# A change to a kernel

A Trainium2 kernel in raw Bass. Each change is traced through the code before it is run; then its result is given, and at the end why.

## The inputs

From the reference program:

~~~python
kernel_name = 'mk_decoder_preln_d1_seqx_r2_47ac77'
~~~

The reference program's inputs, by name, type and shape:

~~~text
x: float32 [16, 224, 512]
ctx_1024: float32 [16, 750, 512]
mask_1x1xSxS2_fk1: float32 [1, 1, 224, 750]
L0_attn_norm_w: float32 [512]
L0_attn_W_in: float32 [512, 2048]
L0_attn_conv_w: float32 [1024, 4]
L0_attn_conv_b: float32 [1024]
L0_attn_W_x: float32 [1024, 96]
L0_attn_W_dt: float32 [64, 1024]
L0_attn_b_dt: float32 [1024]
L0_attn_A_log: float32 [1024, 16]
L0_attn_D: float32 [1024]
L0_attn_W_out: float32 [1024, 512]
L0_xattn_Wq: float32 [512, 512]
L0_xattn_bq: float32 [512]
L0_xattn_Wk: float32 [512, 512]
L0_xattn_bk: float32 [512]
L0_xattn_Wv: float32 [512, 512]
L0_xattn_bv: float32 [512]
L0_xattn_Wo: float32 [512, 512]
L0_xattn_bo: float32 [512]
L0_ffn_w1: float32 [2048, 512]
L0_ffn_b1: float32 [2048]
L0_ffn_w2: float32 [512, 2048]
L0_ffn_b2: float32 [512]
~~~

## The kernel

This version passes the check below. Parts that the changes do not touch are left out, as marked.

~~~python
from contextlib import ExitStack
import numpy as np
import concourse.bass as bass
from concourse import mybir
P = 128
F32 = mybir.dt.float32
F32R = mybir.dt.float32r
ALU = mybir.AluOpType
ACT = mybir.ActivationFunctionType
AX_X = mybir.AxisListType.X
BANK = 512
EPS = 1e-5
# ... lines 13 to 54 left out
class Early:
    def __init__(self, mem, L, D, DI, R, N, KEYS, F, KC=125):
        TT, KD, M, FT = L // 2, D // P, DI // P, F // P
# ... lines 58 to 76 left out
        for name, shape, at, dtype in (
            ("x_0", [P, 4, D], place["keys0"], F32), ("x_1", [P, 4, D], place["hT"], F32),
            ("x_2", [P, 4, D], place["hT"] + 4 * row, F32), ("rows", [P, 4, D], place["v0"], F32),
            ("rowsT_hi", [P, KD, 4 * P], place["wq"], F32R), ("rowsT_lo", [P, KD, 4 * P], place["xt0"], F32R),
            *((f"{name}_w2_{i}", [P, D], at, dtype) for name, dtype in (("raw", F32), ("sign", F32R))
              for i, at in enumerate((place["keys0"] + 4 * row, place["v0"] + 4 * row, place["v0"] + 5 * row))),
# ... lines 83 to 95 left out
def mamba_phase(nc, t, x1_dram, bc_dram, du_dram, k_dram, v_dram, wsum, ident, shared, early):
    B, L, D = t["x"].shape
# ... lines 98 to 100 left out
    M = DI // P
# ... lines 102 to 110 left out
    PAIRS = M // 2
    SLOTS = G4 * M
# ... lines 113 to 119 left out
    KC = 125
    CHUNKS = t["ctxT"].shape[2] // KC
# ... lines 122 to 124 left out
    UNITS = 2 * CHUNKS
    OUTS = len(shared.kv_out)
    LAST = M - 2
# ... lines 128 to 131 left out
    with ExitStack() as stack:
# ... lines 133 to 167 left out
        S = mem.semaphores(
# ... lines 169 to 173 left out
            "tap", "conv", "z", "xs", "zs", "xd_ps", "xd", "bc", "dt_ps", "log_part", "square", "part",
# ... lines 175 to 185 left out
        def spaced(first, step):
            return [first + step * pair for pair in range(PAIRS)]
        FIRST = {
            "row_stats": [-65], "squares": [-60], "guess": [-58], "gains": [-54], "h": [-53], "hT": [-51], "keep_hT": [-50],
# ... lines 190 to 194 left out
        SECOND = {
            "load": [-20], "row_stats": [-16], "squares": [-15], "guess": [-14], "gains": [-13], "h": [-12], "hT": [-11],
            "keep_hT": [-10], "load_x": [-7, 1, 3, 5], "load_z": [-6, 2, 4, 6], "x": spaced(0, 2), "tap": spaced(1, 2),
# ... lines 198 to 201 left out
        LATER = {
            "load": [-68], "row_stats": [-64], "squares": [-60], "guess": [-58], "gains": [-54], "h": [-53], "hT": [-51],
            "keep_hT": [-50], "load_x": spaced(-52, 4), "load_z": spaced(-50, 4), "x": spaced(-49, 4), "tap": spaced(-48, 4),
# ... lines 205 to 220 left out
        for n, slot in enumerate(kv_slot):
# ... lines 222 to 225 left out
        bank_of = {}
        def products(g):
            return (G4 - 1) * (g // G4) + g % G4
        def in_unit(b, name, pair):
            if b == 0:
                return pair + (PAIRS if name == "z" else 0)
            return 2 * (PAIRS * b + pair) + (name == "z")
        of_unit = {in_unit(b, name, pair): (name, PAIRS * b + pair)
                   for b in range(B) for name in ("x", "z") for pair in range(PAIRS)}
        def rows(buffer):
            return buffer[:, 0:CHUNK].rearrange("p (q l) -> p q l", q=Q)
        def pair_of_tiles(name, b, pair):
            return work[:, bank_of[name, b, pair], 0:2 * L].rearrange("p (j l) -> p j l", j=2)
        def tensor_program():
            freed = [None] * BANKS
            turn = [0]
            def take_bank(unit, sem, value):
                bank = bank_of[unit] = turn[0] % BANKS
                turn[0] += 1
                if freed[bank] is not None:
                    pe.wait_ge(*freed[bank])
                freed[bank] = (S[sem], value)
                return bank
# ... lines 249 to 258 left out
            def transpose_h(b):
                pe.wait_ge(S["h"], 2 * (b + 1))
                for half in range(2):
                    bank = take_bank(("hT", b, half), "hT", 2 * b + half + 1)
                    for k in range(2 * half, 2 * half + 2):
                        for i in range(2):
                            col = (k % 2) * L + i * TT
                            mm = pe.transpose(work[:, bank, col:col + TT], h[:, i, k * P:(k + 1) * P],
                                              ident[0:TT, 0:TT])
                    mm.then_inc(S["hT_ps"], 1)
            def project(b, name, pair):
# ... lines 270 to 272 left out
                bank = take_bank((name, b, pair), "z" if name == "z" else "conv", PAIRS * b + pair + 1)
# ... lines 274 to 279 left out
            def x_dbl(b):
                bank = take_bank(("xd", b, 0), "bc", b + 1)
# ... lines 282 to 286 left out
            def dt_raw(b, pair):
                bank = take_bank(("dt", b, pair), "part", PAIRS * b + pair + 1)
# ... lines 289 to 294 left out
            def out_proj(b, i):
                bank = take_bank(("o", b, i), "sum", 2 * b + i + 1)
                pe.wait_ge(S["gated"], b + 1)
                if b == 0:
                    pe.wait_ge(S["w_out_in"], 16)
                for m in range(M):
                    if b == B - 1 and m == LAST:
                        pe.wait_ge(S["gated"], B + 1)
                    mm = pe.matmul(work[0:TT, bank, :], yT[b % 2][:, m, i * TT:(i + 1) * TT], w_out[:, m, :],
                                   start=(m == 0), stop=(m == M - 1))
                mm.then_inc(S["o_ps"], 1)
# ... lines 306 to 313 left out
            def project_kv(n):
                chunk, side, half = n // 4, n % 2, n % 4 // 2
                bank = take_bank(("kv", n), "kv", n + 1)
# ... lines 317 to 332 left out
            for slot in slots:
# ... lines 334 to 345 left out
                for b in range(B):
                    if slot - b * SLOTS in O_SLOTS:
                        out_proj(b, O_SLOTS.index(slot - b * SLOTS))
# ... lines 349 to 352 left out
        def scalar_program():
# ... lines 354 to 384 left out
            def keep_hT(b):
                if b:
                    act.wait_ge(S["z_ps"], PAIRS * b)
                for half in range(2):
                    act.wait_ge(S["hT_ps"], 2 * b + half + 1)
                    for j in range(2):
                        k = 2 * half + j
                        e = act.activation(hT[:, k, :], work[:, bank_of["hT", b, half], j * L:(j + 1) * L],
                                           ACT.Copy, scale=norm_w[:, k:k + 1])
                    e.then_inc(S["hT"], 1)
            def keep_kv(n):
                out, bank = kv_out[n % OUTS], bank_of["kv", n]
# ... lines 397 to 407 left out
            def last_tap(b, pair):
                bank = bank_of["x", b, pair]
                act.wait_ge(S["x_ps"], PAIRS * b + pair + 1)
# ... lines 411 to 417 left out
            def keep_z(b, pair):
                bank = bank_of["z", b, pair]
                act.wait_ge(S["z_ps"], PAIRS * b + pair + 1)
# ... lines 421 to 425 left out
            def silus_x(b):
                act.wait_ge(S["conv"], PAIRS * (b + 1))
# ... lines 428 to 432 left out
            def silus_z(b):
                act.wait_ge(S["z"], PAIRS * (b + 1))
# ... lines 435 to 437 left out
            def keep_xd(b):
                bank = bank_of["xd", b, 0]
                act.wait_ge(S["xd_ps"], b + 1)
                if b:
                    act.wait_ge(S["dt_ps"], PAIRS * b)
# ... lines 443 to 445 left out
            def softplus_parts(b, pair):
                n = PAIRS * b + pair
# ... lines 448 to 458 left out
            def softplus_log(b, pair):
                n = PAIRS * b + pair
                cols = slice(2 * pair, 2 * pair + 2)
                act.wait_ge(S["part"], n + 1)
# ... lines 463 to 474 left out
            def wait_for_room():
                for name, value in (("xd_ps", B), ("dt_ps", PAIRS * B), ("hT_ps", 2 * B), ("z_ps", PAIRS * B), ("dt", B),
                                    ("u", B), ("part", PAIRS * B), ("gated", B - 1), ("du_out", 16 * B),
# ... lines 478 to 509 left out
            for slot in slots:
# ... lines 511 to 528 left out
                for b, _ in due(slot, "keep_hT"):
                    keep_hT(b)
# ... lines 531 to 552 left out
        def vector_program():
# ... lines 554 to 564 left out
            def older_taps(b, pair):
                bank = bank_of["x", b, pair]
                dve.wait_ge(S["tap"], PAIRS * b + pair + 1)
# ... lines 568 to 578 left out
            def softplus_series(b, pair):
                cols = slice(2 * pair, 2 * pair + 2)
                series = pair_of_tiles("dt", b, pair)
                dve.wait_ge(S["square"], PAIRS * b + pair + 1)
# ... lines 583 to 585 left out
                dve.scalar_tensor_tensor(
                    out=dt[:, cols, :], in0=series, scalar=LOG1P_SMALL * (LOG1P_SMALL ** 2 / 3 - LOG1P_SMALL / 2 + 1),
                    in1=dt[:, cols, :], op0=ALU.min, op1=ALU.add).then_inc(S["part"], 1)
# ... lines 589 to 603 left out
            def add_y(turn_of):
                b, pair = turn_of // PAIRS, turn_of % PAIRS
# ... lines 606 to 610 left out
            def add_residual(b, i):
                bank = bank_of["o", b, i]
                dve.wait_ge(S["o_ps"], 2 * b + i + 1)
                dve.wait_ge(S["res"], b + 1)
                dve.tensor_tensor(xt[b % XS][:, i, :], xt[b % XS][:, i, :], work[0:TT, bank, :],
                                  ALU.add).then_inc(S["sum"], 1)
# ... lines 617 to 641 left out
            for slot in slots:
# ... lines 643 to 659 left out
                for b in range(B):
                    at = slot - b * SLOTS
                    if at - 3 in O_SLOTS:
                        add_residual(b, O_SLOTS.index(at - 3))
# ... lines 664 to 666 left out
        def gpsimd_program():
# ... lines 668 to 701 left out
            def softplus_sum(b):
                pool.wait_ge(S["part"], PAIRS * (b + 1))
                pool.wait_ge(S["log_part"], PAIRS * (b + 1))
# ... lines 705 to 710 left out
            def gate(b):
                pool.wait_ge(S["y"], PAIRS * (b + 1))
                pool.wait_ge(S["zs"], 2 * (b + 1))
                pool.tensor_tensor(yT[b % 2][:], yT[b % 2][:], zs[b % ZS][:], ALU.mult).then_inc(S["gated"], 1)
            def gate_last(tiles, pairs):
                b = B - 1
                pool.wait_ge(S["y"], PAIRS * b + pairs)
# ... lines 718 to 727 left out
            for slot in range(slots[0], ALL + 50):
# ... lines 729 to 743 left out
                if slot == ALL - 1:
                    gate_last(slice(0, LAST), PAIRS - 1)
                if slot == ALL + 4:
                    gate_last(slice(LAST, M), PAIRS)
                    rsqrt_of_next()
        def sync_program():
# ... lines 750 to 797 left out
            def load_ctx(chunk):
                if chunk >= 2:
                    sp.wait_ge(S["kv_ps"], 4 * (chunk - 1))
                b, first = chunk // (CHUNKS // 2), chunk % (CHUNKS // 2) * WIDE
# ... lines 802 to 816 left out
            for slot in slots:
# ... lines 818 to 832 left out
                for n in kept_at.get(slot - 1, ()):
                    store_kv(n)
                    if n % 4 == 3 and n // 4 + 2 < CHUNKS // 2 * B:
# ... lines 836 to 857 left out
def attention_phase(nc, t, x1_dram, x2_dram, k_dram, v_dram, mv_dram, mv2, row_mv, wsum, ident, shared, early, sps):
    B, D, KEYS = t["ctxT"].shape
# ... lines 860 to 862 left out
    HEADS = 16
    DH = D // HEADS
    GROUP = P // DH
    GROUPS = HEADS // GROUP
    SLOTS = HEADS
    KC = 125
    CHUNKS = KEYS // KC
    HALF = KEYS // 2
    PAIRS = CHUNKS // 2
    SCALE = float(DH) ** -0.5
    N_ALL = B * SLOTS
    assert KC * CHUNKS == KEYS and CHUNKS % 2 == 0 and 2 * L <= BANK
    pe, act, dve, pool, sp = nc.tensor, nc.scalar, nc.vector, nc.gpsimd, nc.sync
    with ExitStack() as stack:
        mem = Memory(nc, stack, "b_")
        wq, wo, bq, mask, ln, hT = (early[name] for name in ("wq", "wo", "bq", "mask", "ln", "hT"))
        bv = mem.sbuf("bv", [P, KD])
        bv_wide = mem.sbuf("bv_wide", [P, KD, TT])
        bo = mem.sbuf("bo", [P, D])
        stats1, mv1, var_eps, guess, tmp, rstd = (early[n] for n in ("stats", "mv", "var_eps", "guess", "tmp", "rstd"))
        keys = [early["keys0"], mem.sbuf("keys1", [P, GROUPS, KEYS])]
        q32 = [mem.sbuf(f"q32_{i}", [P, L]) for i in range(2)]
        v = [early["v0"], mem.sbuf("v1", [KC, CHUNKS, D])]
        xt = [early["xt0"], mem.sbuf("xt1", [TT, 2, D])]
        stats = mem.sbuf("stats", [TT, 2, 6])
        sc = [*(mem.sbuf(f"sc{i}", [TT, GROUP, KEYS]) for i in range(2)),
              mem.inside("sc2", [TT, GROUP, KEYS], shared.scores)]
        half_min = mem.sbuf("half_min", [TT, 2, GROUP])
        nmax = mem.sbuf("nmax", [TT, 3, GROUP])
        esum = mem.sbuf("esum", [TT, 2, HEADS])
        rsum = mem.sbuf("rsum", [TT, 2, GROUP])
        rwide = mem.sbuf("rwide", [TT, 2, GROUP, DH])
        pT = [mem.sbuf(f"pT{i}", [KC, 2, GROUP * CHUNKS, TT]) for i in range(2)]
        rb = mem.sbuf("rb", [P, L])
        oT = [mem.sbuf(f"oT{i}", [P, GROUPS, L]) for i in range(2)]
        x2_var, x2_guess, x2_tmp = (mem.sbuf(name, [TT, 2]) for name in ("x2_var", "x2_guess", "x2_tmp"))
        alpha2 = mem.sbuf("alpha2", [P, KD])
        diag = mem.sbuf("diag", [P, KD, P])
        ones = mem.sbuf("ones", [P, P])
        last_w2 = mem.arena("last_w2", [P, D])
        raw_w2 = [*(early[f"raw_w2_{i}"] for i in range(3)), mem.inside("raw_w2_3", [P, D], last_w2)]
        s2 = [*(early[f"sign_w2_{i}"] for i in range(3)), mem.inside("sign_w2_3", [P, D], last_w2, F32R)]
        alpha1, alpha2_row, b1, b2 = (early[name] for name in ("alpha1", "alpha2_row", "b1", "b2"))
        rows_in, rows, rowsT = early["x_0"], early["rows"], (early["rowsT_hi"], early["rowsT_lo"])
        F = t["w1"].shape[0]
# ... lines 908 to 914 stand in the diff
        ups = mem.psum("ups", [P, 2, BANK])
        S = mem.semaphores(
            "bv_in", "bo_in", "w1_in", "k0", "k1",
            "xin0", "xin1", "xout0", "xout1", "stats1", "row_var", "row_log", "row_guess", "rstd",
            "ln", "res", "unit", "hT", "q32", "v0", "v1", "bv", "bo",
            "s_ps", "ttr", "nmax", "exp", "t_ps", "pt_act", "pt_dve",
            "rwide", "rb", "pv", "oT", "x2", "x2_read", "stats", "stats_out", "dve_step", "pool_step",
            "x2_var", "x2_log", "x2_guess", "x2_rstd", "biases", "const", "alpha2", "alpha2_row", "s1", "mv_in0", "mv_in1",
            "rows_in", "w2_in", "w2", "rows", "rows_hi", "rows_lo", "f_ps")
        slots = range(-6, B * SLOTS + SLOTS // 2 + 4)
        unit_of, bank_of = {}, {}
        def buffer_of(block):
            return block % 3 if block < THREE else (block - THREE) % 2
        def used_by(block):
            return next((n for n in range(block - 1, -1, -1) if buffer_of(n) == buffer_of(block)), None)
        def loads(b):
            return b // 2 + b % 2
        def pairs_of(tile):
            return tile // PAIRS, tile % PAIRS
        def place(m, pair):
            first = m % 2 * 2 * CHUNKS + 4 * pair
            return pT[m // GROUP % 2][:, m // 2 % 2, first:first + 4, :]
        def transposed(tile):
            return tps[0:KC, tile % 2, 0:4 * TT].rearrange("p (c l) -> p c l", c=4)
        def tensor_program():
            freed = [None, None]
            count = [0]
            def take_bank(unit, sem, value):
                bank = bank_of[unit] = count[0] % 2
                count[0] += 1
                if freed[bank] is not None:
                    pe.wait_ge(*freed[bank])
                freed[bank] = (S[sem], value)
                return bank
# ... lines 949 to 952 left out
            def transpose_h(b, part):
                bank = take_bank(("hT", b, part), "hT", 2 * (b - 1) + part + 1)
                pe.wait_ge(S["ln"], b)
                for k2 in range(2):
                    for i in range(2):
                        mm = pe.transpose(ups[:, bank, k2 * L + i * TT:k2 * L + (i + 1) * TT],
                                          ln[:, i, (2 * part + k2) * P:(2 * part + k2 + 1) * P], ident[0:TT, 0:TT])
                signal(("hT", b, part), mm)
            def value_bias():
                bank = take_bank("bv", "bo", 1)
# ... lines 963 to 967 left out
            def project_q(b, g):
                G = b * GROUPS + g
                bank = take_bank(("q", G, 0), "q32", G + 1)
                if b:
                    pe.wait_ge(S["hT"], 2 * b)
                for k in range(KD):
                    mm = pe.matmul(ups[:, bank, 0:L], wq[:, k, g * P:(g + 1) * P], hT[:, k, :],
                                   start=(k == 0), stop=(k == KD - 1))
                signal(("q", G, 0), mm)
            def scores(n):
                G, i, half = n // GROUP, n // 2 % 2, n % 2
                b, g = G // GROUPS, G % GROUPS
                if b:
                    pe.wait_ge(S[f"k{b % 2}"], 16 * loads(b))
                pe.wait_ge(S["q32"], G + 1)
                if n:
                    pe.wait_ge(S["ttr"], GROUP * n)
                for j in range(GROUP):
                    rows = slice(j * DH, (j + 1) * DH)
                    mm = pe.matmul(sps[0:TT, j, 0:HALF], q32[G % 2][rows, i * TT:(i + 1) * TT],
                                   keys[b % 2][rows, g, half * HALF:(half + 1) * HALF], start=True, stop=True)
                mm.then_inc(S["s_ps"], 1)
            def transpose_p(m, pair):
                tile = m * PAIRS + pair
                pe.wait_ge(S["exp"], 2 * m + (1 if pair == 0 else 2))
                if tile >= 2:
                    n, before = pairs_of(tile - 2)
                    if before == 1:
                        pe.wait_ge(S["pt_dve"], n + 1)
                    else:
                        pe.wait_ge(S["pt_act"], 2 * n + before // 2 + 1)
                for c in range(4):
                    head, chunk = divmod(4 * pair + c, CHUNKS)
                    mm = pe.transpose(tps[0:KC, tile % 2, c * TT:(c + 1) * TT],
                                      sc[buffer_of(m // 2)][:, 2 * (m % 2) + head, chunk * KC:(chunk + 1) * KC],
                                      ident[0:TT, 0:TT])
                mm.then_inc(S["t_ps"], 1)
            def spread_sums(G):
                bank = take_bank(("r", G, 0), "rb", G + 1)
                pe.wait_ge(S["rwide"], G + 1)
                for i in range(2):
# ... lines 1009 to 1027 stand in the diff
                for g in range(GROUPS):
                    mm = pe.matmul(ups[0:TT, bank, :], oT[b % 2][:, g, i * TT:(i + 1) * TT], wo[:, g, :],
                                   start=(g == 0), stop=(g == GROUPS - 1))
                signal(("o", b, i), mm)
            def spread_alpha():
                bank = take_bank("alpha", "alpha2_row", 1)
                pe.wait_ge(S["const"], KD + 1)
                for k in range(KD):
                    mm = pe.matmul(ups[:, bank, k * P:(k + 1) * P], ones[:], diag[:, k, :], start=True, stop=True)
                signal("alpha", mm)
            def transpose_rows(k):
                bank = take_bank(("rows", k), "rows_lo", k + 1)
                pe.wait_ge(S["rows"], 1)
                for i in range(4):
                    mm = pe.transpose(ups[:, bank, i * P:(i + 1) * P], rows[:, i, k * P:(k + 1) * P], ident[:])
                signal(("rows", k), mm)
            def hidden(f):
                pe.wait_ge(S["s1"], KD)
                pe.wait_ge(S["rows_lo"], KD)
                pe.wait_ge(S["ttr"], GROUP * N_ALL)
                for k in range(KD):
                    for part in range(2):
                        mm = pe.matmul(sps[:, f, 0:T], shared.s1[:, k, f * P:(f + 1) * P], rowsT[part][:, k, :],
                                       start=(k == 0 and part == 0), stop=(k == KD - 1 and part == 1))
                mm.then_inc(S["f_ps"], 1)
            for slot in slots:
                before = 3 <= slot <= N_ALL + 2
                if slot == 3:
                    value_bias()
                if slot == 8:
                    spread_alpha()
# ... lines 1059 to 1086 stand in the diff
                hidden(f)
            pe.wait_ge(S["f_ps"], 3)
        def scalar_program():
            def keep_hT(b, part):
                act.wait_ge(S["unit"], unit_of["hT", b, part])
                act.wait_ge(S["unit"], unit_of["q", b * GROUPS - 1, 0])
                act.activation(hT[:, 2 * part:2 * part + 2, :],
                               ups[:, bank_of["hT", b, part], 0:2 * L].rearrange("p (k l) -> p k l", k=2),
                               ACT.Copy).then_inc(S["hT"], 1)
            def guess_rsqrt(b):
                act.wait_ge(S["row_var"], b)
                act.activation(guess[:], var_eps[:], ACT.Ln).then_inc(S["row_log"], 1)
                act.wait_ge(S["row_log"], b)
                act.activation(guess[:], guess[:], ACT.Exp, scale=-0.5).then_inc(S["row_guess"], 1)
            def keep_q(G):
                g = G % GROUPS
                act.wait_ge(S["unit"], unit_of["q", G, 0])
                if G >= 2:
                    act.wait_ge(S["s_ps"], GROUP * (G - 1))
                act.activation(q32[G % 2][:], ups[:, bank_of["q", G, 0], 0:L], ACT.Identity, bias=bq[:, g:g + 1],
                               scale=SCALE).then_inc(S["q32"], 1)
            def exponential(n):
                block, j = n // GROUP, n % GROUP
                G = block // 2
                head = G % GROUPS * GROUP + j
                act.wait_ge(S["nmax"], block + 1)
                if G >= GROUPS:
                    act.wait_ge(S["rwide"], G - GROUPS + 1)
                scores = sc[buffer_of(block)][:, j, :]
                act.activation(scores, scores, ACT.Exp, scale=-1.0, bias=nmax[:, block % 3, j:j + 1],
                               accum_out=esum[:, block % 2, head:head + 1]).then_inc(S["exp"], 1)
            def keep_pT(m, pair):
                tile = m * PAIRS + pair
                act.wait_ge(S["t_ps"], tile + 1)
                if m >= 2 * GROUP:
                    act.wait_ge(S["pv"], m // GROUP - 1)
                act.activation(place(m, pair), transposed(tile), ACT.Copy).then_inc(S["pt_act"], 1)
            def keep_sums(G):
                act.wait_ge(S["unit"], unit_of["r", G, 0])
                if G:
                    act.wait_ge(S["oT"], G)
                act.activation(rb[:], ups[:, bank_of["r", G, 0], 0:L], ACT.Copy).then_inc(S["rb"], 1)
            def sign_w1(k, loaded):
                act.wait_ge(S["w1_in"], 16 * loaded)
                act.activation(shared.s1[:, k, :], shared.raw_1[:, k, :], ACT.Sign).then_inc(S["s1"], 1)
            def sign_w2(i):
                act.wait_ge(S["w2_in"], 16 * 4)
                act.activation(s2[i][:], raw_w2[i][:], ACT.Sign).then_inc(S["w2"], 1)
            def guess_rsqrt_x2(b):
                act.wait_ge(S["x2_var"], b + 1)
                act.activation(x2_guess[:], x2_var[:], ACT.Ln).then_inc(S["x2_log"], 1)
                act.wait_ge(S["x2_log"], b + 1)
                act.activation(x2_guess[:], x2_guess[:], ACT.Exp, scale=-0.5).then_inc(S["x2_guess"], 1)
            def keep_rows(k):
                act.wait_ge(S["unit"], unit_of["rows", k])
                act.wait_ge(S["unit"], unit_of["q", B * GROUPS - 1, 0])
                act.activation(rowsT[0][:, k, :], ups[:, bank_of["rows", k], :], ACT.Copy).then_inc(S["rows_hi"], 1)
            for slot in slots:
                before = 3 <= slot <= N_ALL + 2
                if slot - 3 * SLOTS in range(2):
                    sign_w1(2 + slot - 3 * SLOTS, 1)
                if slot - LAST - 14 in range(2):
# ... lines 1149 to 1180 stand in the diff
        def vector_program(steps):
            def stats_of_x1(b):
                dve.wait_ge(S[f"xin{b % 2}"], 16 * loads(b))
                for i in range(2):
                    steps.after(dve.bn_stats(stats1[:, i, :], xt[b % 2][:, i, :]))
                steps.settle()
                if b >= 2:
                    dve.wait_ge(S["ln"], b - 1)
                    dve.wait_ge(S["row_var"], b - 1)
                for i in range(2):
                    e = dve.bn_aggr(mv1[:, i, :], stats1[:, i, :])
                e.then_inc(S["stats1"], 1)
            def normalise(b):
                dve.wait_ge(S["stats1"], b)
                dve.wait_ge(S["rstd"], b)
                if b >= 2:
                    dve.wait_ge(S["unit"], unit_of["hT", b - 1, 1])
                for i in range(2):
                    e = dve.tensor_scalar(ln[:, i, :], xt[b % 2][:, i, :], mv1[:, i, 0:1], rstd[:, i:i + 1],
                                          ALU.subtract, ALU.mult)
                e.then_inc(S["ln"], 1)
            def widen_bv():
                dve.wait_ge(S["bv_in"], 16)
                dve.tensor_copy(bv_wide[:], bv[:].unsqueeze(2).broadcast_to([P, KD, TT])).then_inc(S["bv"], 1)
            def fold_bv():
                dve.wait_ge(S["unit"], unit_of["bv"])
                dve.wait_ge(S["bo_in"], 16)
                dve.tensor_tensor(bo[0:TT, :], bo[0:TT, :], ups[0:TT, bank_of["bv"], :], ALU.add).then_inc(S["bo"], 1)
            def negate_and_mask(n):
                block, half = n // 2, n % 2
                cols = slice(half * HALF, (half + 1) * HALF)
                dve.wait_ge(S["s_ps"], n + 1)
                if half == 0 and block:
                    dve.wait_ge(S["nmax"], block)
                if half == 0 and block >= 3:
                    dve.wait_ge(S["t_ps"], 2 * PAIRS * (used_by(block) + 1))
                for j in range(GROUP):
# ... lines 1218 to 1221 left out
                if half:
                    dve.wait_ge(S["ttr"], GROUP * (n + 1))
                    dve.tensor_tensor(nmax[:, block % 3, :], half_min[:, 0, :], half_min[:, 1, :],
                                      ALU.min).then_inc(S["nmax"], 1)
            def keep_pT(m):
                tile = m * PAIRS + 1
                dve.wait_ge(S["t_ps"], tile + 1)
                if m >= 2 * GROUP:
                    dve.wait_ge(S["pv"], m // GROUP - 1)
                dve.tensor_copy(place(m, 1), transposed(tile)).then_inc(S["pt_dve"], 1)
            def invert_sums(b, g):
                G = b * GROUPS + g
                dve.wait_ge(S["exp"], 2 * GROUP * (G + 1))
                if G:
                    dve.wait_ge(S["unit"], unit_of["r", G - 1, 0])
                steps.after(dve.reciprocal(rsum[:], esum[:, :, g * GROUP:(g + 1) * GROUP]))
                steps.settle()
                for i in range(2):
                    e = dve.tensor_copy(rwide[:, i], rsum[:, i, :].unsqueeze(2).broadcast_to([TT, GROUP, DH]))
                e.then_inc(S["rwide"], 1)
            def scale_o(b, g):
                G = b * GROUPS + g
                dve.wait_ge(S["pv"], G + 1)
                dve.wait_ge(S["rb"], G + 1)
                if b >= 2:
                    dve.wait_ge(S["unit"], unit_of["o", b - 2, 1])
                dve.tensor_tensor(oT[b % 2][:, g, :], ups[:, bank_of["pv", G, 0], 0:L], rb[:],
                                  ALU.mult).then_inc(S["oT"], 1)
            def add_residual(b, i):
                dve.wait_ge(S["unit"], unit_of["o", b, i])
                dve.wait_ge(S["res"], b + 1)
                dve.tensor_tensor(xt[b % 2][:, i, :], xt[b % 2][:, i, :], ups[0:TT, bank_of["o", b, i], :],
                                  ALU.add).then_inc(S["x2"], 1)
# ... lines 1255 to 1258 left out
                for i in range(2):
                    e = dve.bn_stats(stats[:, i, :], xt[b % 2][:, i, :])
                e.then_inc(S["x2_read"], 1)
                dve.wait_ge(S["x2_read"], b + 1)
                for i in range(2):
                    e = dve.bn_aggr(mv2[:, 2 * b + i, :], stats[:, i, :])
                e.then_inc(S["stats"], 1)
            def scales():
                dve.tensor_scalar(alpha1[:], wsum[:, 0:FT], 1.0 / D, None, ALU.mult)
                dve.tensor_reduce(alpha2[:], wsum[:, FT:].rearrange("p (r c) -> p r c", c=F // D), AX_X,
                                  ALU.add).then_inc(S["alpha2"], 1)
                dve.wait_ge(S["alpha2"], 1)
                for k in range(KD):
                    dve.tensor_scalar(diag[:, k, :], ident[:], alpha2[:, k:k + 1], 1.0 / F, ALU.mult,
                                      ALU.mult).then_inc(S["const"], 1)
                dve.memset(ones[:], 1.0).then_inc(S["const"], 1)
            def keep_alpha():
                dve.wait_ge(S["unit"], unit_of["alpha"])
                dve.tensor_copy(alpha2_row[:], ups[:, bank_of["alpha"], 0:D]).then_inc(S["alpha2_row"], 1)
            def normalise_rows():
                dve.wait_ge(S["rows_in"], 16)
                dve.wait_ge(S["mv_in0"], 16)
                dve.wait_ge(S["pv"], GROUPS * (B - 1))
                for i in range(4):
                    e = dve.tensor_scalar(rows[:, i, :], rows_in[:, i, :], row_mv[:, i, 0:1], row_mv[:, i, 1:2],
                                          ALU.subtract, ALU.mult)
                e.then_inc(S["rows"], 1)
            def split_rows(k):
                dve.wait_ge(S["rows_hi"], k + 1)
                dve.wait_ge(S["unit"], unit_of["hT", B - 1, 1])
                dve.wait_ge(S["xout0"], 16 * (B // 2))
                dve.tensor_tensor(rowsT[1][:, k, :], ups[:, bank_of["rows", k], :], rowsT[0][:, k, :].bitcast(F32),
                                  ALU.subtract).then_inc(S["rows_lo"], 1)
            for slot in slots:
                before = 3 <= slot <= N_ALL + 2
                if slot == 2:
                    widen_bv()
                if slot == 6:
                    scales()
                if slot == 9:
                    keep_alpha()
                if slot == 5:
# ... lines 1301 to 1308 stand in the diff
                    at = slot - b * SLOTS
                    if at == -6 and b:
                        stats_of_x1(b)
                    if at == -5 and b:
                        normalise(b)
                    if 6 <= at < 6 + SLOTS and (at - 6) % 4 == 0:
                        invert_sums(b, (at - 6) // 4)
                    if at == SLOTS + 8:
                        row_stats(b)
                if before:
# ... lines 1319 to 1328 stand in the diff
                    split_rows(ROWS_AT.index(slot))
        def gpsimd_program():
            steps = Steps(pool, S["pool_step"])
            def rsqrt_of_rows(b):
                pool.wait_ge(S["stats1"], b)
                if b >= 2:
                    pool.wait_ge(S["row_guess"], b - 1)
                pool.tensor_scalar(var_eps[:], mv1[:, :, 1], EPS, None, ALU.add).then_inc(S["row_var"], 1)
                pool.wait_ge(S["row_guess"], b)
                pool.wait_ge(S["row_var"], b)
                if b >= 2:
                    pool.wait_ge(S["ln"], b - 1)
                newton_rsqrt(steps, rstd[:], guess[:], var_eps[:], tmp[:]).then_inc(S["rstd"], 1)
            def rsqrt_of_x2(b):
                pool.wait_ge(S["stats"], b + 1)
                if b:
                    pool.wait_ge(S["x2_guess"], b)
                pool.tensor_scalar(x2_var[:], mv2[:, 2 * b:2 * b + 2, 1], EPS, None, ALU.add).then_inc(S["x2_var"], 1)
                pool.wait_ge(S["x2_guess"], b + 1)
                pool.wait_ge(S["x2_var"], b + 1)
                newton_rsqrt(steps, mv2[:, 2 * b:2 * b + 2, 1], x2_guess[:], x2_var[:], x2_tmp[:]).then_inc(S["x2_rstd"], 1)
            def add_bo(b):
                if b:
                    pool.wait_ge(S["ln"], b)
                else:
                    pool.wait_ge(S["bo"], 1)
                for i in range(2):
                    e = pool.tensor_tensor(xt[b % 2][:, i, :], xt[b % 2][:, i, :], bo[0:TT, :], ALU.add)
                e.then_inc(S["res"], 1)
            for slot in slots:
                for b in range(B):
                    at = slot - b * SLOTS
                    if at == -6 and b:
                        rsqrt_of_rows(b)
# ... lines 1363 to 1366 left out
        def sync_program():
# ... lines 1368 to 1383 left out
            def load_v(b):
                if b >= 2:
                    sp.wait_ge(S["pv"], GROUPS * (b - 1))
                sp.dma_start(v[b % 2][:], v_dram[b].rearrange("(c p) d -> p c d", p=KC)).then_inc(S[f"v{b % 2}"], 16)
            def load_w1(half):
                if half == 0:
                    sp.wait_ge(S["t_ps"], 2 * PAIRS * THREE)
# ... lines 1391 to 1402 left out
            def load_w2():
                sp.wait_ge(S["pv"], GROUPS * (B - 1))
                for i in range(4):
                    sp.dma_start(raw_w2[i][:], t["w2T"][i * P:(i + 1) * P, :]).then_inc(S["w2_in"], 16)
            ready = (B - 1) * L // P
            for slot in slots:
                if slot == 2 * SLOTS:
                    load_w1(1)
                if slot == LAST + 9:
                    load_w1(0)
                if slot == LAST - SLOTS:
                    load_mv(0, 4, "mv_in0")
                if slot == LAST + 4:
                    load_rows()
                    load_w2()
                if slot == LAST + 12:
                    load_mv(4, ready, "mv_in1")
# ... lines 1420 to 1444 left out
def ffn_phase(nc, t, x2_dram, mv_dram, out, row_mv, ident, shared, early, first_s2, stored, sps):
    B, L, D = x2_dram.shape
# ... lines 1447 to 1455 left out
    with ExitStack() as stack:
# ... lines 1457 to 1472 left out
        S = mem.semaphores(
            *(f"w2_{a}" for a in range(1, KD)), "xin0", "xin1", "xin2", "xout0", "xout1", "xout2", "mv_in", "sign", "ln", "res", "h_ps", "h_hi", "h_lo", "f_ps", "gelu", "g_hi", "g_lo", "o_ps", "o_tile", "prod", "sum", "sum_dve")
# ... lines 1475 to 1480 left out
        ready = (B - 1) * L // P
        def tensor_program():
            def transpose_h(c, k):
                pe.wait_ge(S["ln"], c)
                if (c - 1) * KD + k:
                    pe.wait_ge(S["h_lo"], (c - 1) * KD + k)
                for i in range(TILES):
                    mm = pe.transpose(tps[:, i * P:(i + 1) * P], ln[:, i, k * P:(k + 1) * P], ident[:])
                mm.then_inc(S["h_ps"], 1)
            def hidden(n):
# ... lines 1491 to 1495 left out
                for k in range(KD):
                    for part in range(2):
                        mm = pe.matmul(fps[:, n % 3, 0:T], s1[:, k, f * P:(f + 1) * P], hT[c % 2][part][:, k, :],
                                       start=(k == 0 and part == 0), stop=(k == KD - 1 and part == 1))
                mm.then_inc(S["f_ps"], 1)
            def second(n):
# ... lines 1502 to 1505 left out
                for i in range(TILES):
                    if f == 0 and c:
                        pe.wait_ge(S["prod"], TILES * (c - 1) + i + 1)
                    for part in range(2):
                        mm = pe.matmul(ops[:, i, :], gT[n % (LAG + 1)][part][:, i * P:(i + 1) * P], s2[f],
                                       start=(f == 0 and part == 0), stop=(f == FT - 1 and part == 1))
# ... lines 1512 to 1515 left out
            def last_second():
                pe.wait_ge(S["g_lo"], ALL)
                for i in range(TILES):
                    for n in range(ALL - LAG, ALL):
                        for part in range(2):
                            mm = pe.matmul(ops[:, i, :], gT[n % (LAG + 1)][part][:, i * P:(i + 1) * P], s2[n % FT],
                                           start=False, stop=(n == ALL - 1 and part == 1))
# ... lines 1523 to 1534 left out
        def loads(c):
            return c // 3 + (c % 3 > 0)
# ... lines 1537 to 1571 left out
        def vector_program():
            def normalise(c):
                dve.wait_ge(S[f"xin{c % 3}"], 16 * loads(c))
# ... lines 1575 to 1642 left out
        def sync_program():
# ... lines 1644 to 1650 left out
            def load_mv():
                sp.wait_ge(stored["stats_out"], 16 * B)
                sp.dma_start(row_mv[:, ready:, :], mv_dram.rearrange("b l c -> (b l) c").rearrange("(n p) c -> p n c", p=P)
                             [:, ready:, :]).then_inc(S["mv_in"], 16)
# ... lines 1655 to 1686 left out
    B, L, D = t["x"].shape
# ... lines 1688 to 1735 left out
~~~

## The check

Each version is built for the chip and then run in the instruction-level simulator with its race detector on. The run must end, and the outputs must be finite and agree with the reference within bounds. A version can fail by a data race, a semaphore race, a deadlock, NaN or inf, wrong values, a read of memory that it has not written, or a refusal by the build. The simulator fills memory that was never written with NaN and refuses most reads of bytes that still belong to an earlier tile.

## Change 1, to the kernel above

~~~diff
--- before.py
+++ after.py
@@ -908,7 +908,8 @@
         FT = F // P
         T = 4 * P
         LAST = (B - 1) * SLOTS
-        ROWS_AT = (LAST + 12, LAST + 13, LAST + 16, LAST + 17)
+        ROWS_AT = (LAST + 13, LAST + 14, LAST + 17, LAST + 18)
+        Q_AT = (-2, 1, 5, 9)
         THREE = LAST // 2 + 3
         assert THREE % 3 == 0 and (GROUP * KEYS <= 2 * F)
         tps = mem.psum("tps", [P, 2, BANK])
@@ -1009,19 +1010,22 @@
                     mm = pe.matmul(ups[:, bank, i * TT:(i + 1) * TT], rwide[:, i].rearrange("p j d -> p (j d)"),
                                    ident[0:TT, 0:TT], start=True, stop=True)
                 signal(("r", G, 0), mm)
-            def weigh_v(b, g):
+            def weigh_v(b, g, part):
                 G = b * GROUPS + g
-                bank = take_bank(("pv", G, 0), "oT", G + 1)
-                pe.wait_ge(S["pt_act"], 2 * GROUP * (G + 1))
-                pe.wait_ge(S["pt_dve"], GROUP * (G + 1))
-                if b:
-                    pe.wait_ge(S[f"v{b % 2}"], 16 * loads(b))
-                for c in range(CHUNKS):
+                if part == 0:
+                    take_bank(("pv", G, 0), "oT", G + 1)
+                    pe.wait_ge(S["pt_act"], 2 * GROUP * (G + 1))
+                    pe.wait_ge(S["pt_dve"], GROUP * (G + 1))
+                    if b:
+                        pe.wait_ge(S[f"v{b % 2}"], 16 * loads(b))
+                bank = bank_of["pv", G, 0]
+                for c in range(part * CHUNKS // 2, (part + 1) * CHUNKS // 2):
                     for j in range(GROUP):
                         mm = pe.matmul(ups[j * DH:(j + 1) * DH, bank, 0:L],
                                        v[b % 2][:, c, (g * GROUP + j) * DH:(g * GROUP + j + 1) * DH],
                                        pT[G % 2][:, :, j * CHUNKS + c, :], start=(c == 0), stop=(c == CHUNKS - 1))
-                mm.then_inc(S["pv"], 1)
+                if part:
+                    mm.then_inc(S["pv"], 1)
             def out_proj(b, i):
                 bank = take_bank(("o", b, i), "x2", 2 * b + i + 1)
                 pe.wait_ge(S["oT"], GROUPS * (b + 1))
@@ -1059,28 +1063,24 @@
                 if 0 <= slot < N_ALL:
                     scores(slot)
                 if before:
-                    transpose_p(slot - 3, 0)
+                    for pair in range(PAIRS):
+                        transpose_p(slot - 3, pair)
                 for b in range(B):
                     at = slot - b * SLOTS
-                    if -3 <= at < -3 + SLOTS and (at + 3) % 4 == 0:
-                        project_q(b, (at + 3) // 4)
-                    if 7 <= at < 7 + SLOTS and (at - 7) % 4 == 0:
-                        weigh_v(b, (at - 7) // 4)
-                if before:
-                    transpose_p(slot - 3, 1)
+                    if at in Q_AT:
+                        project_q(b, Q_AT.index(at))
+                    if at == -3 and b:
+                        transpose_h(b, 0)
+                        transpose_h(b, 1)
+                    if at - SLOTS - 6 in range(2):
+                        out_proj(b, at - SLOTS - 6)
                 for b in range(B):
                     at = slot - b * SLOTS
-                    if at == -4 and b:
-                        transpose_h(b, 0)
-                        transpose_h(b, 1)
-                    if 7 <= at < 7 + SLOTS and (at - 7) % 4 == 0:
-                        spread_sums(b * GROUPS + (at - 7) // 4)
-                    if at == SLOTS + 4:
-                        out_proj(b, 0)
-                    if at == SLOTS + 6:
-                        out_proj(b, 1)
-                if before:
-                    transpose_p(slot - 3, 2)
+                    for part in range(2):
+                        if 7 <= at - part < 7 + SLOTS and (at - part - 7) % 4 == 0:
+                            weigh_v(b, (at - part - 7) // 4, part)
+                    if 8 <= at < 8 + SLOTS and (at - 8) % 4 == 0:
+                        spread_sums(b * GROUPS + (at - 8) // 4)
                 if slot in ROWS_AT:
                     transpose_rows(ROWS_AT.index(slot))
             for f in range(3):
@@ -1149,32 +1149,30 @@
                     sign_w1(slot - LAST - 14, 2)
                 if slot - LAST - 10 in range(4):
                     sign_w2(slot - LAST - 10)
-                ready = 1 <= slot <= N_ALL
+                ready = 2 <= slot <= N_ALL + 1
+                for b in range(B):
+                    at = slot - b * SLOTS
+                    if at - 1 in Q_AT:
+                        keep_q(b * GROUPS + Q_AT.index(at - 1))
+                    if at == -2 and b:
+                        keep_hT(b, 0)
+                        keep_hT(b, 1)
+                    if 9 <= at < 9 + SLOTS and (at - 9) % 4 == 0:
+                        keep_sums(b * GROUPS + (at - 9) // 4)
+                if ready:
+                    exponential(2 * slot - 4)
                 if before:
                     keep_pT(slot - 3, 0)
-                if ready and slot % 2 == 0:
-                    exponential(2 * slot - 2)
-                for b in range(B):
-                    at = slot - b * SLOTS
-                    if -3 <= at < -3 + SLOTS and (at + 3) % 4 == 0:
-                        keep_q(b * GROUPS + (at + 3) // 4)
                 for b in range(B):
                     at = slot - b * SLOTS
                     if at == -5 and b:
                         guess_rsqrt(b)
-                    if at == -4 and b:
-                        keep_hT(b, 0)
-                        keep_hT(b, 1)
-                    if 7 <= at < 7 + SLOTS and (at - 7) % 4 == 0:
-                        keep_sums(b * GROUPS + (at - 7) // 4)
                     if at == SLOTS + 9:
                         guess_rsqrt_x2(b)
                 if ready:
-                    exponential(2 * slot - 1 - slot % 2)
+                    exponential(2 * slot - 3)
                 if before:
                     keep_pT(slot - 3, 2)
-                if ready and slot % 2:
-                    exponential(2 * slot - 1)
                 if slot in ROWS_AT:
                     keep_rows(ROWS_AT.index(slot))
             act.preload_act_table_set("gelu_and_others")
@@ -1301,8 +1299,8 @@
                     fold_bv()
                 for b in range(B):
                     at = slot - b * SLOTS
-                    if 8 <= at < 8 + SLOTS and (at - 8) % 4 == 0:
-                        scale_o(b, (at - 8) // 4)
+                    if 9 <= at < 9 + SLOTS and (at - 9) % 4 == 0:
+                        scale_o(b, (at - 9) // 4)
                 if 0 <= slot < N_ALL:
                     negate_and_mask(slot)
                 for b in range(B):
@@ -1319,10 +1317,8 @@
                     keep_pT(slot - 3)
                 for b in range(B):
                     at = slot - b * SLOTS
-                    if at == SLOTS + 4:
-                        add_residual(b, 0)
-                    if at == SLOTS + 6:
-                        add_residual(b, 1)
+                    if at - SLOTS - 6 in range(2):
+                        add_residual(b, at - SLOTS - 6)
                 if slot == LAST + 10:
                     normalise_rows()
                 if slot in ROWS_AT:
~~~

### Trace

1. The diff, in order.
- Constants: `ROWS_AT` moves one slot later; `Q_AT = (-2, 1, 5, 9)` is new.
- PE `weigh_v`: split over `part` 0 and 1. The bank is taken in part 0 (`ups`, two banks), and `pv` is incremented in part 1.
- PE slot loop: three `transpose_p` calls together (`tps`, `t_ps`); `project_q` by `Q_AT`; `transpose_h` at -3; `out_proj` at SLOTS+6 and +7; `weigh_v` parts at 7+4g and 8+4g; `spread_sums` at 8+4g.
- ACT loop: `keep_q` one slot after its projection, `keep_hT` at -2, `keep_sums` at 9+4g, exponentials 2s-4 and 2s-3.
- DVE loop: `scale_o` at 9+4g; `add_residual` at SLOTS+6 and +7.

2. Constants. `HEADS = 16`, and KD = 4 gives D = 512, so DH = 32, GROUP = 4, GROUPS = 4, SLOTS = 16. The calls with pairs 0, 1, 2 give PAIRS = 3, CHUNKS = 6. LAST = 16(B-1).

3. Exponentials: does each find its maximum? At slot s they read block (s-2)//2. `nmax` of a block comes from `negate_and_mask` at slot 2·block+1, at most s-1. First trip: slot 2 needs `nmax` 1 from DVE slot 1. The last, slot N_ALL+1, gives indices 2·N_ALL-2 and 2·N_ALL-1, the whole count. `transpose_p(s-3, …)` needs `exp` 2s-4, reached by index 2s-5 in ACT slot s-1. Closed.

4. Three transposes in a row on two `tps` halves. Tile 3m+2 waits `pt_act` 2m+1, from `keep_pT(m, 0)`. In that ACT slot it follows `keep_q`, `keep_hT` and `keep_sums`, whose PE units were issued one slot earlier, and an exponential closed in step 3. Tile 3m waits `pt_dve` m; tile 3m+1 waits `pt_act` 2m. None of these inverts an order.

5. Queries. Projections for b=0 are at slots -2, 1, 5, 9, kept at -1, 2, 6, 10, and scores need them at 0, 4, 8, 12. For G = 2, `keep_q` waits `s_ps` 4, reached by scores(3) at slot 3. For b=1, `transpose_h` is at slot 13, `keep_hT` at 14 and `project_q` in PE slot 14, waiting `hT` 2. `keep_hT` waits for units issued at slot 13 or before. In ACT slot 14 it precedes everything that waits on slot 14's transposes. This closes.

6. The split accumulation. Does anything clear the half-finished sum between parts? Each head j writes its own 32-partition quadrant with `start=(c == 0)`. The Trainium skill's page on PSUM states that `first_mm` clears one bank over the written quadrants, so the four groups are independent, and c = 3..5 add where bits are set. Another unit would have to use the same bank to disturb them; the bank order decides that.

7. Units taken on PE, count by count, from
`bank = bank_of[unit] = count[0] % 2` and `if freed[bank] is not None: pe.wait_ge(*freed[bank])`:
- 0: q0, slot -2, bank 0, freed by `q32` 1
- 1: q1, slot 1, bank 1, `q32` 2
- 2: bv, slot 3, bank 0, `bo` 1
- 3: q2, slot 5, bank 1, `q32` 3
- 4: pv0 part 0, slot 7, bank 0, freed by `oT` 1
- 5: alpha, slot 8, bank 1, `alpha2_row` 1
- 6: r0, slot 8, bank 0.
For b=1 the first bank user is `transpose_h` at slot 13, so nothing else falls in this range.

8. Does `spread_alpha` really fall between pv0 and r0? `if slot == 8: spread_alpha()` stands at the head of the slot body, ahead of both b loops. Part 0 ran at slot 7; `spread_sums` now has `at == 8`, so it runs at the end of slot 8. The removed code had `spread_sums` at `at == 7`, after `weigh_v` in the same slot, so alpha came after both and r0 took the bank opposite pv0.

9. What does r0's take wait for? `freed[0]` holds `("oT", 1)` from unit 4, so PE waits for `oT` ≥ 1 inside `take_bank(("r", G, 0), "rb", G + 1)`. `oT` is incremented by `scale_o`, which first does `dve.wait_ge(S["pv"], G + 1)`, met by part 1, and `dve.wait_ge(S["rb"], G + 1)`, so it needs `rb` 1. `rb` is incremented by `keep_sums(0)`, after `act.wait_ge(S["unit"], unit_of["r", 0, 0])`. That unit is signalled only after r0's matmuls, which stand behind PE's wait on `oT`. The circle is r0 → `oT` 1 → `rb` 1 → r0. No timing opens it.

10. Could PE be held earlier, or something else raise `oT`? Unit 4 waits `bo` 1, given by `fold_bv` at DVE slot 5 after bv's unit. Unit 5 waits `q32` 3, given at ACT slot 6. `const` reaches KD+1 = 5 from `scales` at DVE slot 6. `weigh_v` of G=0 waits `pt_act` 8 and `pt_dve` 4, which are m = 0..3, kept in slots 3..6. PE thus reaches r0's wait. In the printed lines `oT` is raised only by `scale_o`.

11. The other groups. For G = 1: part 0 at slot 11, part 1 at 12, r1 at 12, no unit between. In general nothing new is taken after part 0 at slots ≡ 3 mod 4 or before part 1 at slots ≡ 0: `Q_AT` gives residues 1 and 2, `transpose_h` 1, `ROWS_AT` 1 and 2, and `out_proj` 2 and 3, placed before part 0. Only slot 8 has the intruder.

12. Rows at the end: LAST+13, 14, 17, 18 take banks around pv at LAST+15 and LAST+19, not inside a pair. The last `out_proj` is at LAST+23 and slots run to LAST+27, so it is issued.

13. Forecast. No race or wrong value turned up before slot 8. The alpha unit shifts the alternation so that r0 needs the bank of pv0, whose release itself needs r0. This is certain on every schedule and should stop the run as a deadlock of PE, ACT and DVE.

Verdict before the run: it deadlocks (chance of passing: 2 in 100).

### Result

The version deadlocked.

~~~text
DeadlockException: Deadlock detected!
simulate(): machine quiescent with 24 timeline(s) still parked — deadlock:
  core 0 I-19396: parked on SemWait { wait: SyncWait { sync_type: semaphore, id: 133, ant_name: Some("b_oT"), wait_mode: sem_ge_imm, wait_value: Some(1), wait_reg: None }, receive_overhead_ns: 12 }
  core 0 I-28489: parked on SemWait { wait: SyncWait { sync_type: semaphore, id: 116, ant_name: Some("b_unit"), wait_mode: sem_ge_imm, wait_value: Some(6), wait_reg: None }, receive_overhead_ns: 8 }
  core 0 I-32170: parked on SemWait { wait: SyncWait { sync_type: semaphore, id: 131, ant_name: Some("b_rb"), wait_mode: sem_ge_imm, wait_value: Some(1), wait_reg: None }, receive_overhead_ns: 7 }
[cut]
~~~

## Trying a fix

Step 9 found this circle: the first line is PE's `b_oT` 1 inside r0's `take_bank`; `b_unit` 6 is ACT's `keep_sums(0)`, r0 being the sixth unit signalled; `b_rb` 1 is DVE's `scale_o`. Moving alpha to slot 7 puts pv0 and r0 on opposite banks.

~~~diff
--- before.py
+++ after.py
@@ -1059,5 +1059,5 @@
                 if slot == 3:
                     value_bias()
-                if slot == 8:
+                if slot == 7:
                     spread_alpha()
                 if 0 <= slot < N_ALL:
~~~

Alpha takes bank 0 after `bo` 1, pv0 bank 1 after `q32` 3, r0 bank 0 after `alpha2_row` 1. `keep_alpha` heads DVE slot 9, before `scale_o`, and needs only alpha's unit; `const` 5 comes from DVE slot 6. The two units of each later pair stay adjacent. The shifted banks of later units recount without a circle. The risk left is a second fault hidden behind slot 8, likeliest in the left-out loads and stores. Chance of passing: 88 in 100.

The patched version passed the check.

The run confirms that with alpha at slot 7 the circle is gone and that no second fault shows in the simulator; the patched version was not run on a chip. The patch cures the fault and keeps every line of change 1. It adds one tie: r0 now waits for `alpha2_row` 1, which `keep_alpha` raises at DVE slot 9.

The try's sentence on the shifted banks of later units is wrong: r0 is unit 6 with or without the patch, so no later unit changes its bank. Only the release that q3 (unit 7, bank 1) waits for changes, from `alpha2_row` 1 to `oT` 1, and the r0 that `oT` 1 needs is issued ahead of q3.

## Why change 1 failed

The rule comes from the code: a unit must not need a bank whose release depends on that unit or on one that PE issues after it. `take_bank` deals two banks in turn, and the bank of a pv is released only after its r, so no other unit may be taken between the two. With one between, r itself needs the bank of pv; with two or more, the second of them needs it and holds PE ahead of r.

In the first kernel `spread_sums` followed `weigh_v` in slot 7, before alpha, so r0 got bank 1, released by `q32` 3. The same waits would hang a chip too (not run).

The trace in hindsight. The forecast was right, and by the real cause. Steps 7 to 9 decided it: the bank count, the place of `spread_alpha` ahead of `spread_sums` in slot 8, and the circle that follows. The message settles step 10: PE did reach r0's wait, and DVE, parked on `rb`, had already passed its `pv` wait. Step 9's signalling of r0 rests on the left-out `signal`; the parked `b_unit` value agrees with it. Step 11's claim that only slot 8 has an intruder recounts correctly, and the patched version, which moves only alpha, bears it out in the simulator. No second fault was named, and none showed.

To carry over. When a change moves units that take banks in turn, recount the order including one-off units such as `spread_alpha`. For each take, follow the inherited release wait and check that it does not depend on the unit being issued or on anything the same engine issues after it.
